# A change to a kernel

A Trainium2 kernel in raw Bass. Each change is traced through the code before it is run; then its result is given, and at the end why.

## The inputs

The reference program's inputs, by name, type and shape:

~~~text
L0_attn_x: float32 [4, 1024, 128]
L0_attn_Wq: float32 [128, 128]
L0_attn_bq: float32 [128]
L0_attn_Wk: float32 [128, 128]
L0_attn_bk: float32 [128]
L0_attn_Wv: float32 [128, 128]
L0_attn_bv: float32 [128]
L0_attn_Wo: float32 [128, 128]
L0_attn_bo: float32 [128]
L0_attn_layerscale: float32 [128]
L0_ffn_gate_w: float32 [8, 128]
L0_ffn_expert_bias: float32 [8]
L0_ffn_w_up: float32 [8, 512, 128]
L0_ffn_w_down: float32 [8, 128, 512]
~~~

## The kernel

This version passes the check below. Parts that the changes do not touch are left out, as marked.

~~~python
from contextlib import ExitStack
import numpy as np
import concourse.bass as bass
from concourse import mybir
F32 = mybir.dt.float32
F32R = mybir.dt.float32r
I32 = mybir.dt.int32
U32 = mybir.dt.uint32
ALU = mybir.AluOpType
ACT = mybir.ActivationFunctionType
AX = mybir.AxisListType
P = 128
LN_EPS = 1e-5
GATE_EPS = 1e-6
class Count:
    def __init__(self, sem):
        self.sem, self.n = sem, 0
    def up(self, ins):
        self.n += 1
        ins.then_inc(self.sem, 1)
    def settle(self, eng, ins):
        self.up(ins)
        eng.wait_ge(self.sem, self.n)
def build_program(nc, x, Wq, bq, Wk, bk, Wv, bv, Wo, bo, layerscale, gate_w, expert_bias, w_up, w_down, out):
    B, S, D = x.shape
    E, I, _ = w_up.shape
    assert D == P and S % 512 == 0 and I == 512
    BT = S // P
    NT = B * BT
    HALVES = 2
    HT = NT // HALVES
# ... lines 32 to 39 stand in the diff
    LOG_S = float(np.log(np.float32(S)))
    K_SCALE = float(1.0 / np.sqrt(np.float32(D)))
    xs = [nc.dram_tensor(f"sorted_x{h}", [FT * P, D], F32, kind="Internal").ap() for h in range(HALVES)]
    ys = [nc.dram_tensor(f"sorted_y{h}", [FT * P, D], F32, kind="Internal").ap() for h in range(HALVES)]
    x_t = x.rearrange("b (t p) d -> p (b t) d", p=P)
    out_t = out.rearrange("b (t p) d -> p (b t) d", p=P)
    with ExitStack() as ctx:
        def sb(name, shape, dt=F32):
            return ctx.enter_context(nc.sbuf_tensor(name, shape, dt))
        def sem(name):
            return ctx.enter_context(nc.semaphore(name))
        X = sb("X", [P, NT, D])
        XN2 = sb("XN2", [P, NT, D])
        wup_hi = sb("wup_hi", [P, E * I], F32R)
        wup_lo = sb("wup_lo", [P, E * I], F32R)
        wdn = sb("wdn", [P, E * IC * 2 * D], F32R)
# ... lines 56 to 59 left out
        w_o = sb("w_o", [P, P])
        b_row = sb("b_row", [P, 6, P])
# ... lines 62 to 65 left out
        ident = sb("ident", [P, P])
        ones = sb("ones", [P, P])
        before = sb("before", [P, P])
        zeros = sb("zeros", [P, 2, D])
        neg_log_s = sb("neg_log_s", [P, 1])
        xn = sb("xn", [P, BT, D])
# ... lines 72 to 76 left out
        QK = sb("QK", [P, BT, 2, P])
        V = sb("V", [P, 2, BT, D])
        probs = sb("probs", [P, 2, S])
# ... lines 80 to 86 stand in the diff
        mv_n = sb("mv_n", [P, BT, 2])
        ss_qk = sb("ss_qk", [P, 2, BT])
        ss_p = sb("ss_p", [P, BT])
        r_x = sb("r_x", [P, BT])
# ... lines 91 to 96 stand in the diff
        thr = sb("thr", [P, HT])
        tix = sb("tix", [P, FT])
        m1 = sb("m1", [P, HT])
# ... lines 100 to 114 left out
        exf = sb("exf", [P, FT])
        exp_packed = sb("exp_packed", [P, FT])
        experts = sb("experts", [P, HALVES, FT], I32)
# ... lines 118 to 140 stand in the diff
        up_loaded = [sem(f"up_loaded{i}") for i in range(2)]
        dn_loaded = [sem(f"dn_loaded{i}") for i in range(2)]
        cleared = sem("cleared")
# ... lines 144 to 147 left out
        act_drained = sem("act_drained")
        dve_drained = sem("dve_drained")
        scores_done = sem("scores_done")
        probs_ready = sem("probs_ready")
        pv_done = sem("pv_done")
        oT_ready = sem("oT_ready")
# ... lines 154 to 164 left out
        xn2_ready = sem("xn2_ready")
        exp_in = sem("exp_in")
        exp_out = sem("exp_out")
# ... lines 168 to 174 stand in the diff
        up_done = sem("up_done")
        hid_ready = sem("hid_ready")
        hT_done = sem("hT_done")
        hhi_ready = sem("hhi_ready")
# ... lines 179 to 203 stand in the diff
        NJ = B * BT
        for J in range(NJ):
            b, j = divmod(J, BT)
# ... lines 207 to 212 left out
            if b > HB and (b - 1) % HB == 0 and j == 1:
                plan.append(("step", J, ("rt", (b - 1) // HB - 1, 0)))
# ... lines 215 to 223 stand in the diff
        number = {s: n for n, s in enumerate(steps)}
        act_at, dve_at, na, nd = {}, {}, 0, 0
# ... lines 226 to 235 left out
        def _(sp):
# ... lines 237 to 243 left out
            for b in range(1, B):
                sp.dma_start(X[:, b * BT:(b + 1) * BT, :], x_t[:, b * BT:(b + 1) * BT, :]).then_inc(x_loaded[b], 16)
            sp.wait_ge(consts, 4)
            for h in range(HALVES):
                sp.dma_start(xs[h].rearrange("(p r) d -> p r d", p=P), zeros[:, 0:1, :].to_broadcast([P, FT, D])).then_inc(cleared, 16)
            for e in range(E):
                if e >= 2:
# ... lines 251 to 281 stand in the diff
        def _(pool):
            own = Count(s_pool)
# ... lines 284 to 297 left out
            def rsqrt(dst, src, scale, n):
                own.settle(pool, pool.tensor_scalar(nv[:, 0:n], src, scale, LN_EPS, ALU.mult, ALU.add))
                own.settle(pool, pool.tensor_scalar(dst.bitcast(I32), nv[:, 0:n].bitcast(I32), -0.5, float(0x5f3759df), ALU.mult, ALU.add))
                own.settle(pool, pool.tensor_scalar(nh[:, 0:n], nv[:, 0:n], -0.5, None, ALU.mult))
                for _ in range(3):
                    own.settle(pool, pool.tensor_tensor(ntm[:, 0:n], dst, nh[:, 0:n], ALU.mult))
                    own.settle(pool, pool.tensor_tensor(ntm[:, 0:n], dst, ntm[:, 0:n], ALU.mult))
                    own.settle(pool, pool.tensor_scalar(ntm[:, 0:n], ntm[:, 0:n], 1.5, None, ALU.add))
                    own.settle(pool, pool.tensor_tensor(dst, dst, ntm[:, 0:n], ALU.mult))
# ... lines 307 to 322 left out
            def scatter(h, t_from, t_to):
                if t_from == 0:
                    if h == 0:
                        pool.wait_ge(cleared, 16 * HALVES)
                    pool.wait_ge(xn2_ready, (h + 1) * HB)
                    pool.wait_ge(routed, h + 1)
                for t in range(t_from, t_to):
                    for k in range(TOPK):
                        pool.indirect_dma_start(xs[h][:, :], bass.IndirectOffsetOnAxis(ap=slots[:, h, k, t:t + 1], axis=0),
                                                XN2[:, h * HT + t, :], None).then_inc(scattered[h], 16)
# ... lines 333 to 343 stand in the diff
                                                bass.IndirectOffsetOnAxis(ap=slots[:, h, k, g * BT % HT + t:g * BT % HT + t + 1], axis=0)
                                                ).then_inc(gathered[g], 16)
# ... lines 346 to 348 left out
            for b in range(B):
# ... lines 350 to 359 left out
                if b == B - 1:
                    scatter(0, 3, HT)
# ... lines 362 to 369 stand in the diff
            def act_step(s):
                kind, b, g = s
                W = bank(s)
# ... lines 373 to 386 left out
                elif kind == "wd":
                    act.activation(wdn_parts(b)[:, :, 0, :], W.rearrange("p (c h) -> p c h", h=D), ACT.Copy).then_inc(act_drained, 1)
# ... lines 389 to 391 left out
            def scale_q(b):
                act.wait_ge(rk_ready, b + 1)
# ... lines 394 to 399 stand in the diff
                if what == "scores":
                    b, j = divmod(J, BT)
                    if J == 0:
                        act.wait_ge(consts, 4)
                    act.wait_ge(scores_done, J + 1)
                    if J >= 2:
                        act.wait_ge(pv_done, J - 1)
                    act.activation(probs[:, J % 2, :], psS[:, J % 2, :], ACT.Sigmoid, bias=neg_log_s[:, 0:1],
                                   scale=K_SCALE).then_inc(probs_ready, 1)
                elif what == "pv":
                    if J % BT == BT - 1:
                        act.wait_ge(pv_done, J + 1)
# ... lines 412 to 458 stand in the diff
            def split3(dst, lhs, rhs, start=True, stop=True):
                pe.matmul(dst, lhs[0], rhs[0], start=True, stop=False)
                pe.matmul(dst, lhs[0], rhs[1], start=False, stop=False)
                return pe.matmul(dst, lhs[1], rhs[0], start=False, stop=True)
            def pe_step(s):
                kind, b, g = s
                W = bank(s)
                if number[s] >= 2:
                    last = steps[number[s] - 2]
# ... lines 468 to 535 left out
            def pv(J):
                b, j = divmod(J, BT)
                pe.wait_ge(probs_ready, J + 1)
                if j == 0 and b > 0:
                    pe.wait_ge(oT_ready, b)
                for g in range(QG):
# ... lines 542 to 613 stand in the diff
            def stats(dst_mv, src, base_t):
                for t in range(BT):
                    ins = dve.bn_stats(bst[:, t, :], src[:, base_t + t, :])
                own.settle(dve, ins)
                for t in range(BT):
                    ins = dve.bn_aggr(dst_mv[:, t, :], bst[:, t, :])
                return ins
# ... lines 621 to 641 left out
            def centre(dst, src, i, width=P):
                own.settle(dve, dve.tensor_reduce(wsum[:, i:i + 1], src, AX.X, ALU.add))
                own.settle(dve, dve.tensor_scalar(wsum[:, i:i + 1], wsum[:, i:i + 1], -1.0 / P, None, ALU.mult))
                ins = dve.tensor_scalar(dst, src, wsum[:, i:i + 1], None, ALU.add)
                return ins
            def dve_step(s):
                kind, b, g = s
                W = bank(s)
# ... lines 650 to 652 left out
                if "A" in READERS[kind]:
                    dve.wait_ge(act_drained, act_at[s])
                cols = slice(g * 512, (g + 1) * 512)
                if kind == "wa":
                    dve.wait_ge(row_loaded, 16 * 6)
# ... lines 658 to 667 stand in the diff
                    own.settle(dve, centre(b_row[:, 1, :], b_row[:, 1, :], 5))
                    dve.engine_nop().then_inc(weights_ready, 1)
                    return
                if kind == "gt":
                    dve.tensor_copy(gate_T[:, :], W[:, 0:E]).then_inc(dve_drained, 1)
                elif kind == "qkv":
                    if g == 0 and b > 0:
                        dve.wait_ge(step_done, number[("kT", b - 1, 1)] + 1)
                        dve.wait_ge(rk_ready, b)
                        if b >= 2:
                            dve.wait_ge(pv_done, BT * (b - 1))
                    dve.tensor_tensor(QK[:, g, :, :], W[:, 0:2 * P].rearrange("p (a d) -> p a d", a=2), b_row[:, 0:2, :], ALU.add)
# ... lines 680 to 688 stand in the diff
                                      ).then_inc(dve_drained, 1)
                elif kind == "kT":
                    dve.tensor_tensor(kT_lo[:, b % 2, cols], W, kT_hi[:, b % 2, cols].bitcast(F32), ALU.subtract
                                      ).then_inc(dve_drained, 1)
                elif kind == "wd":
                    dve.tensor_tensor(wdn_parts(b)[:, :, 1, :], W.rearrange("p (c h) -> p c h", h=D), wdn_parts(b)[:, :, 0, :].bitcast(F32),
                                      ALU.subtract).then_inc(dve_drained, 1)
                elif kind == "wu":
                    e = slice(b * I, (b + 1) * I)
                    dve.tensor_tensor(wup_lo[:, e], W, wup_hi[:, e].bitcast(F32), ALU.subtract).then_inc(dve_drained, 1)
                elif kind == "pj":
                    bias = b_row[:, 3:4, :].to_broadcast([P, GT, D])
                    ins = dve.tensor_tensor(proj[:, g * GT:(g + 1) * GT, :], W.rearrange("p (t d) -> p t d", d=D), bias, ALU.add)
# ... lines 702 to 710 stand in the diff
                    ins = dve.tensor_tensor(L[:, b * BT:(b + 1) * BT, :], W[:, 0:BT * E].rearrange("p (t e) -> p t e", e=E), bias, ALU.add)
                    ins.then_inc(dve_drained, 1)
                    dve.wait_ge(dve_drained, dve_at[s])
# ... lines 714 to 716 left out
            def residual(b):
                dve.wait_ge(rp_ready, b + 1)
                for t in range(BT):
                    T = b * BT + t
                    ins = dve.scalar_tensor_tensor(out=X[:, T, :], in0=proj[:, t, :], scalar=r_p[:, t:t + 1], in1=X[:, T, :],
# ... lines 722 to 753 left out
            def route_slots(h, W):
# ... lines 755 to 767 left out
                own.settle(dve, dve.tensor_tensor(ext[:, :, :], endt[:, :].unsqueeze(1).to_broadcast([P, FT, E]),
                                                  tix[:, :].unsqueeze(2).to_broadcast([P, FT, E]), ALU.is_le))
# ... lines 770 to 777 stand in the diff
                own.settle(dve, dve.tensor_tensor(ra[:, :, :], ra[:, :, :], incl[:, :, :].rearrange("p e t -> p t e"), ALU.add))
                own.settle(dve, dve.tensor_tensor(ra[:, :, :], ra[:, :, :], over_t(base[:, :]), ALU.add))
                for k in range(TOPK):
                    own.settle(dve, dve.tensor_tensor(rb[:, :, :], ra[:, :, :], oh[k][:, :, :], ALU.mult))
# ... lines 782 to 787 stand in the diff
                if s is not None and s[0] == "nT" and s[2] == 0:
                    norm_n(s[1])
# ... lines 790 to 800 left out
                        residual(s[1])
                if what == "scores" and J % BT == 3 and J // BT + 2 < B:
# ... lines 803 to 879 stand in the diff
    import numpy as _np
    import concourse.bacc as _bacc
# ... lines 882 to 885 left out
    for name in _INS:
        a = _np.ascontiguousarray(inputs[name])
        arrays[f"in_{name}_dram"] = a
        args.append(nc.dram_tensor(f"in_{name}_dram", a.shape, _mybir.dt.from_np(a.dtype), kind="ExternalInput").ap())
    shape = inputs['L0_attn_x'].shape
    args.append(nc.dram_tensor("out_0_dram", shape, _mybir.dt.float32, kind="ExternalOutput").ap())
# ... lines 892 to 894 left out
~~~

## The check

Each version is built for the chip and then run in the instruction-level simulator with its race detector on. The run must end, and the outputs must be finite and agree with the reference within bounds. A version can fail by a data race, a semaphore race, a deadlock, NaN or inf, wrong values, a read of memory that it has not written, or a refusal by the build. The simulator fills memory that was never written with NaN and refuses most reads of bytes that still belong to an earlier tile.

## Change 1, to the kernel above

~~~diff
--- before.py
+++ after.py
@@ -32,8 +32,11 @@
     HB = B // HALVES
     TOPK = 2
     FT = (HT * P * TOPK + E * (P - 1)) // P
-    LOOPS = (FT - 4) // 2
-    AHEAD = 6
+    STEPS = FT + 3
+    PEEL = (13, 5)
+    UNROLL = 4
+    LOOPS = [(FT - 6 - n) // UNROLL for n in PEEL]
+    PACK = UNROLL + 3
     IC = I // P
     QG = S // 512
     GT = 512 // P
@@ -80,7 +83,7 @@
         oT = sb("oT", [P, S])
         proj = sb("proj", [P, BT, D])
         xn2T = xnT
-        scrap = sb("scrap", [P, P])
+        scrap = sb("scrap", [P, GT, P])
         L = sb("L", [P, NT, E])
         bst = sb("bst", [P, BT, 6])
         mv_x = sb("mv_x", [P, BT, 2])
@@ -91,6 +94,8 @@
         r_qk = sb("r_qk", [P, 2, BT])
         r_p = sb("r_p", [P, BT])
         r_n = sb("r_n", [P, BT])
+        mv_f = sb("mv_f", [P, BT, 2])
+        r_f = sb("r_f", [P, 2, BT])
         nv, nh, ntm = (sb(n, [P, 2 * BT]) for n in ("newton_v", "newton_h", "newton_t"))
         desc = sb("desc", [P, E])
         seg = sb("seg", [P, E * HT])
@@ -118,23 +123,23 @@
         gates = sb("gates", [P, HALVES, TOPK, HT])
         slots_f = sb("slots_f", [P, HT])
         slots = sb("slots", [P, HALVES, TOPK, HT], U32)
-        xin = sb("xin", [P, 2, D])
+        xin = sb("xin", [P, 4, D])
         xT_hi = sb("xT_hi", [P, 2, P], F32R)
         xT_lo = sb("xT_lo", [P, 2, P], F32R)
         hid = probs[:, 0, :].rearrange("p (a i) -> p a i", a=2)
         hT_hi = kT_hi[:, 0, :].rearrange("p (a i) -> p a i", a=2)
         hT_lo = kT_lo[:, 0, :].rearrange("p (a i) -> p a i", a=2)
-        yo = sb("yo", [P, 2, D])
+        yo = sb("yo", [P, 4, D])
         G = [QK, V[:, :, :, :].rearrange("p a t d -> p (a t d)").rearrange("p (t k d) -> p t k d", k=TOPK, d=D)]
         fo = proj
-        fz = oT[:, :].rearrange("p (t d) -> p t d", d=D)
+        fz = [oT[:, :].rearrange("p (t d) -> p t d", d=D), xn[:, :, :]]
         psS = ctx.enter_context(nc.psum_tensor("psS", [P, 2, S], F32))
         psO = ctx.enter_context(nc.psum_tensor("psO", [P, S], F32))
         psW = ctx.enter_context(nc.psum_tensor("psW", [P, 2, 512], F32))
         psU = psS[:, 0, :].rearrange("p (a n) -> p a n", a=2)
         psH = psS[:, 1, :].rearrange("p (a n) -> p a n", a=2)
-        psX = psO[:, :].rearrange("p (a n) -> p a n", a=2)
-        psY = psW
+        psX = psO[:, 0:P]
+        psY = psO[:, 512:512 + 2 * D]
         x_loaded = [sem(f"x_loaded{b}") for b in range(B)]
         w_loaded = sem("w_loaded")
         row_loaded = sem("row_loaded")
@@ -168,7 +173,7 @@
         chosen_ready = sem("chosen_ready")
         routed = sem("routed")
         scattered = [sem(f"scattered{h}") for h in range(HALVES)]
-        xin_loaded = [sem(f"xin_loaded{i}") for i in range(2)]
+        xin_loaded = [sem(f"xin_loaded{i}") for i in range(4)]
         xT_done = sem("xT_done")
         xhi_ready = sem("xhi_ready")
         xlo_ready = sem("xlo_ready")
@@ -179,25 +184,27 @@
         hlo_ready = sem("hlo_ready")
         down_done = sem("down_done")
         yo_ready = sem("yo_ready")
-        y_stored = [sem(f"y_stored{i}") for i in range(2)]
+        y_stored = [sem(f"y_stored{i}") for i in range(4)]
         gathered = [sem(f"gathered{g}") for g in range(NT // BT)]
         mixed0 = sem("mixed0")
-        f_in = sem("f_in")
-        f_norm = sem("f_norm")
-        g_free = sem("g_free")
+        mixed = sem("mixed")
+        f_stats = sem("f_stats")
+        rf_ready = sem("rf_ready")
+        f_scaled = sem("f_scaled")
+        f_added = sem("f_added")
         final_ready = sem("final_ready")
         stored = [sem(f"stored{g}") for g in range(NT // BT)]
         s_dve, s_act, s_pool = sem("dve_own"), sem("act_own"), sem("pool_own")
         def front(b):
-            return {0: [("xT", b, 0), ("xT", b, 1)],
-                    1: [("qkv", b, 0), ("qkv", b, 1)], 2: [("qkv", b, 2), ("qkv", b, 3)],
-                    3: [("qkv", b, 4), ("qkv", b, 5)], 4: [("qkv", b, 6), ("qkv", b, 7)],
-                    6: [("qT", b, 0), ("kT", b, 0)], 7: [("qT", b, 1), ("kT", b, 1)]}
+            return {0: [("xT", b, 0), ("xT", b, 1)], 1: [("qkv", b, t) for t in range(0, 3)],
+                    2: [("qkv", b, t) for t in range(3, 6)], 3: [("qkv", b, t) for t in range(6, BT)],
+                    5: [("qT", b, 0), ("kT", b, 0)], 6: [("qT", b, 1), ("kT", b, 1)]}
         def back(b):
-            return {2: [("pj", b, 0), ("pj", b, 1)], 5: [("nT", b, 0), ("nT", b, 1)], 6: [("lg", b, 0)]}
+            return {1: [("pj", b, 0)], 2: [("pj", b, 1)], 5: [("nT", b, 0)], 6: [("nT", b, 1)], 7: [("lg", b, 0)]}
         def weights_of(J):
-            e, odd = J // 4, J % 4
-            return [("wu", e, 0)] if odd == 1 else [("wd", e, 0)] if odd == 3 else []
+            b, j = divmod(J, BT)
+            n = {0: 0, 3: 1, 4: 2, 7: 3}.get(j)
+            return [] if n is None else [("wu" if n % 2 == 0 else "wd", 2 * b + n // 2, 0)]
         plan = [("setup", -1, s) for s in (("wa", 0, 0), ("gt", 0, 0))]
         for s in range(8):
             plan += [("step", -1, st) for st in front(0).get(s, [])]
@@ -215,9 +222,21 @@
             if J > 0:
                 plan.append(("pv", J - 1, None))
         plan.append(("pv", NJ - 1, None))
-        for s in range(8):
-            plan += [("step", NJ, st) for st in back(B - 1).get(s, [])]
-        plan.append(("step", NJ, ("rt", HALVES - 1, 0)))
+        beside = {1: [("pj", B - 1, 0)], 2: [("pj", B - 1, 1)], 8: [("nT", B - 1, 0)], 9: [("nT", B - 1, 1)],
+                  10: [("lg", B - 1, 0)], 12: [("rt", HALVES - 1, 0)]}
+        for i in range(PEEL[0]):
+            plan.append(("expert", i, None))
+            plan += [("step", NJ, st) for st in beside.get(i, [])]
+        def pieces(g):
+            return {0: ("mix", g, 0), 1: ("mix", g, 1), 2: ("stat", g, 0), 3: ("stat", g, 1), 5: ("norm", g, 0), 6: ("norm", g, 1),
+                    7: ("stat2", g, 0), 8: ("stat2", g, 1), 10: ("norm2", g, 0), 11: ("norm2", g, 1)}
+        GROUPS = NT // BT
+        FINAL_FROM = 17
+        final_beside = {}
+        for g in range(GROUPS // 2):
+            for n, piece in pieces(g).items():
+                final_beside.setdefault(FINAL_FROM + 12 * g + n, []).append(piece)
+        final_after = [piece for g in range(GROUPS // 2, GROUPS) for piece in pieces(g).values()]
         READERS = {"wa": "V", "gt": "V", "xT": "A", "qkv": "V", "qT": "AV", "kT": "AV", "pj": "V",
                    "nT": "A", "lg": "V", "wu": "AV", "wd": "AV", "rt": "V"}
         steps = [s for _, _, s in plan if s is not None]
@@ -251,31 +270,39 @@
                     sp.wait_ge(step_done, number[("wd", e - 2, 0)] + 1)
                 sp.dma_start(stage_up[:, e % 2, :, :], w_up[e].rearrange("(c p) h -> p c h", p=P)).then_inc(up_loaded[e % 2], 16)
                 sp.dma_start(stage_dn[:, e % 2, :], w_down[e]).then_inc(dn_loaded[e % 2], 16)
+            def store_final(g):
+                sp.wait_ge(final_ready, g + 1)
+                sp.dma_start(out_t[:, g * BT:(g + 1) * BT, :], fz[g % 2]).then_inc(stored[g], 16)
             for h in range(HALVES):
                 t0 = h * FT
                 sp.wait_ge(scattered[h], 16 * HT * TOPK)
-                for i in range(AHEAD):
-                    if t0 + i >= 2:
-                        sp.wait_ge(xT_done, t0 + i - 1)
-                    sp.dma_start(xin[:, (t0 + i) % 2, :], xs[h][i * P:(i + 1) * P, :]).then_inc(xin_loaded[(t0 + i) % 2], 16)
-                PAIRS = (FT - AHEAD) // 2
-                with sp.Fori(0, PAIRS) as k:
-                    for u in range(2):
-                        sp.wait_ge(yo_ready, k * 2 + (t0 + u + 1))
-                        sp.dma_start(ys[h][bass.ds(k * (2 * P) + u * P, P), :], yo[:, (t0 + u) % 2, :]).then_inc(y_stored[(t0 + u) % 2], 16)
-                        sp.wait_ge(xT_done, k * 2 + (t0 + u + AHEAD - 1))
-                        sp.dma_start(xin[:, (t0 + u + AHEAD) % 2, :], xs[h][bass.ds(k * (2 * P) + (u + AHEAD) * P, P), :]
-                                     ).then_inc(xin_loaded[(t0 + u + AHEAD) % 2], 16)
-                for i in range(2 * PAIRS, FT):
-                    sp.wait_ge(yo_ready, t0 + i + 1)
-                    sp.dma_start(ys[h][i * P:(i + 1) * P, :], yo[:, (t0 + i) % 2, :]).then_inc(y_stored[(t0 + i) % 2], 16)
-                    if i + AHEAD < FT:
-                        sp.wait_ge(xT_done, t0 + i + AHEAD - 1)
-                        sp.dma_start(xin[:, (t0 + i + AHEAD) % 2, :], xs[h][(i + AHEAD) * P:(i + AHEAD + 1) * P, :]
-                                     ).then_inc(xin_loaded[(t0 + i + AHEAD) % 2], 16)
-            for g in range(NT // BT):
-                sp.wait_ge(final_ready, g + 1)
-                sp.dma_start(out_t[:, g * BT:(g + 1) * BT, :], fz[:, :, :] if g % 2 == 0 else xn[:, :, :]).then_inc(stored[g], 16)
+                def load(i, k=0):
+                    t = t0 + i
+                    if i >= UNROLL or h > 0:
+                        sp.wait_ge(xT_done, UNROLL * k + t - UNROLL + 1)
+                    sp.dma_start(xin[:, t % 4, :], xs[h][bass.ds(UNROLL * P * k + i * P, P), :]).then_inc(xin_loaded[t % 4], 16)
+                def step(i, k=0):
+                    if i - 3 >= 0:
+                        sp.wait_ge(yo_ready, UNROLL * k + t0 + i - 2)
+                        sp.dma_start(ys[h][bass.ds(UNROLL * P * k + (i - 3) * P, P), :], yo[:, (t0 + i - 3) % 4, :]
+                                     ).then_inc(y_stored[(t0 + i - 3) % 4], 16)
+                    if i + 6 < FT:
+                        load(i + 6, k)
+                    if h == 1 and i >= PEEL[1]:
+                        for kind, g, half in final_beside.get(i, []):
+                            if kind == "norm2" and half == 1:
+                                store_final(g)
+                for i in range(6):
+                    load(i)
+                for i in range(PEEL[h]):
+                    step(i)
+                with sp.Fori(0, LOOPS[h]) as k:
+                    for u in range(UNROLL):
+                        step(PEEL[h] + u, k)
+                for i in range(PEEL[h] + UNROLL * LOOPS[h], STEPS):
+                    step(i)
+            for g in range(GROUPS // 2, GROUPS):
+                store_final(g)
             for g in range(NT // BT):
                 sp.wait_ge(stored[g], 16)
         @block.gpsimd
@@ -333,11 +360,10 @@
             def gather(g):
                 h = g * BT // HT
                 if g * BT % HT == 0:
-                    last = (h + 1) * FT
-                    pool.wait_ge(y_stored[0], 16 * ((last + 1) // 2))
-                    pool.wait_ge(y_stored[1], 16 * (last // 2))
+                    for r in range(4):
+                        pool.wait_ge(y_stored[r], 16 * len([t for t in range((h + 1) * FT) if t % 4 == r]))
                 if g >= 2:
-                    pool.wait_ge(g_free, g - 1)
+                    pool.wait_ge(mixed, 2 * (g - 1))
                 for t in range(BT):
                     for k in range(TOPK):
                         pool.indirect_dma_start(G[g % 2][:, t, k, :], None, ys[h][:, :],
@@ -362,8 +388,22 @@
             norm_p(B - 1)
             norm_n(B - 1)
             scatter(1, 0, HT)
-            for g in range(NT // BT):
-                gather(g)
+            def final_std(g, n):
+                pool.wait_ge(f_stats, 2 * g + n + 1)
+                rsqrt(r_f[:, 0, :], mv_f[:, :, 1], 1.0, BT)
+                own.settle(pool, pool.tensor_tensor(r_f[:, 1, :], mv_f[:, :, 0], r_f[:, 0, :], ALU.mult))
+                own.settle(pool, pool.tensor_scalar(r_f[:, 1, :], r_f[:, 1, :], -1.0, None, ALU.mult))
+                pool.engine_nop().then_inc(rf_ready, 1)
+            gather(0)
+            gather(1)
+            for g in range(GROUPS // 2):
+                final_std(g, 0)
+                final_std(g, 1)
+            gather(2)
+            gather(3)
+            for g in range(GROUPS // 2, GROUPS):
+                final_std(g, 0)
+                final_std(g, 1)
         @block.scalar
         def _(act):
             own = Count(s_act)
@@ -394,6 +434,42 @@
                 for t in range(BT):
                     ins = act.activation(QK[:, t, 0, :], QK[:, t, 0, :], ACT.Copy, scale=r_qk[:, 0, t:t + 1])
                 ins.then_inc(qs_ready, 1)
+            def expert_step(h, i, k=0):
+                t, k4 = h * FT + i, UNROLL * k
+                if 0 <= i < FT:
+                    act.wait_ge(up_done, k4 + t + 1)
+                    act.activation(hid[:, t % 2, :], psU[:, t % 2, :], ACT.Gelu).then_inc(hid_ready, 1)
+                if i + 2 < FT:
+                    act.wait_ge(xT_done, k4 + t + 3)
+                    act.activation(xT_hi[:, t % 2, :], psX, ACT.Copy).then_inc(xhi_ready, 1)
+                if 0 <= i - 1 < FT:
+                    act.wait_ge(hT_done, k4 + t)
+                    act.activation(hT_hi[:, (t - 1) % 2, :], psH[:, (t - 1) % 2, :], ACT.Copy).then_inc(hhi_ready, 1)
+            def first_tiles(h):
+                for i in range(-2, 0):
+                    expert_step(h, i)
+            def final_piece(kind, g, half):
+                h = g * BT // HT
+                tiles = range(half * BT // 2, (half + 1) * BT // 2)
+                if kind == "mix":
+                    if half == 0:
+                        act.wait_ge(gathered[g], 16 * BT * TOPK)
+                        if g > 0:
+                            act.wait_ge(f_scaled, 4 * (g - 1) + 2)
+                    for t in tiles:
+                        T = g * BT % HT + t
+                        ins = act.activation(fo[:, t, :], G[g % 2][:, t, 0, :], ACT.Copy, scale=gates[:, h, 0, T:T + 1])
+                    ins.then_inc(mixed0, 1)
+                elif kind in ("norm", "norm2"):
+                    n = int(kind == "norm2")
+                    if half == 0:
+                        act.wait_ge(rf_ready, 2 * g + n + 1)
+                        if n == 0 and g >= 2:
+                            act.wait_ge(stored[g - 2], 16)
+                    for t in tiles:
+                        src = fz[g % 2][:, t, :] if n else fo[:, t, :]
+                        ins = act.activation(fz[g % 2][:, t, :], src, ACT.Identity, bias=r_f[:, 1, t:t + 1], scale=r_f[:, 0, t:t + 1])
+                    ins.then_inc(f_scaled, 1)
             for what, J, s in plan:
                 if s is not None and s[0] == "qT" and s[2] == 0:
                     scale_q(s[1])
@@ -412,47 +488,28 @@
                         if J // BT > 0:
                             act.wait_ge(step_done, number[("pj", J // BT - 1, 1)] + 1)
                         act.activation(oT[:, :], psO[:, :], ACT.Copy).then_inc(oT_ready, 1)
+                elif what == "expert":
+                    if J == 0:
+                        first_tiles(0)
+                    expert_step(0, J)
                 elif s[0] == "rt":
                     route_exp(s[1])
                 else:
                     act_step(s)
-            def gelu(par, wait):
-                act.wait_ge(up_done, wait)
-                act.activation(hid[:, par, :], psU[:, par, :], ACT.Gelu).then_inc(hid_ready, 1)
-            def split_hi(par, wait):
-                act.wait_ge(xT_done, wait)
-                act.activation(xT_hi[:, par, :], psX[:, par, 0:P], ACT.Copy).then_inc(xhi_ready, 1)
-            def split_h(par, wait):
-                act.wait_ge(hT_done, wait)
-                act.activation(hT_hi[:, par, :], psH[:, par, :], ACT.Copy).then_inc(hhi_ready, 1)
             for h in range(HALVES):
-                t0 = h * FT
-                split_hi(t0 % 2, t0 + 1)
-                split_hi((t0 + 1) % 2, t0 + 2)
-                gelu(t0 % 2, t0 + 1)
-                split_hi(t0 % 2, t0 + 3)
-                gelu((t0 + 1) % 2, t0 + 2)
-                split_hi((t0 + 1) % 2, t0 + 4)
-                split_h(t0 % 2, t0 + 1)
-                with act.Fori(0, LOOPS) as k:
-                    for u in range(2):
-                        gelu((t0 + u) % 2, k * 2 + (t0 + u + 3))
-                        split_hi((t0 + u) % 2, k * 2 + (t0 + u + 5))
-                        split_h((t0 + u + 1) % 2, k * 2 + (t0 + u + 2))
-                for i in range(2 + 2 * LOOPS, FT + 1):
-                    if i < FT:
-                        gelu((t0 + i) % 2, t0 + i + 1)
-                    if i + 2 < FT:
-                        split_hi((t0 + i) % 2, t0 + i + 3)
-                    split_h((t0 + i - 1) % 2, t0 + i)
-            for g in range(NT // BT):
-                h = g * BT // HT
-                act.wait_ge(gathered[g], 16 * BT * TOPK)
-                if g > 0:
-                    act.wait_ge(f_in, 2 * g - 1)
-                for t in range(BT):
-                    ins = act.activation(fo[:, t, :], G[g % 2][:, t, 0, :], ACT.Copy, scale=gates[:, h, 0, g * BT % HT + t:g * BT % HT + t + 1])
-                ins.then_inc(mixed0, 1)
+                if h > 0:
+                    first_tiles(h)
+                    for i in range(PEEL[h]):
+                        expert_step(h, i)
+                with act.Fori(0, LOOPS[h]) as k:
+                    for u in range(UNROLL):
+                        expert_step(h, PEEL[h] + u, k)
+                for i in range(PEEL[h] + UNROLL * LOOPS[h], STEPS):
+                    expert_step(h, i)
+                    for piece in final_beside.get(i, []) if h == 1 else []:
+                        final_piece(*piece)
+            for piece in final_after:
+                final_piece(*piece)
         @block.tensor
         def _(pe):
             pe.wait_ge(consts, 5)
@@ -542,72 +599,83 @@
                     cols = slice(g * 512, (g + 1) * 512)
                     ins = pe.matmul(psO[:, cols], V[:, b % 2, j, :], probs[:, J % 2, cols], start=(j == 0), stop=(j == BT - 1))
                 ins.then_inc(pv_done, 1)
+            def turn_x(t, k, loads):
+                pe.wait_ge(xin_loaded[t % 4], 16 * k + loads)
+                if t > 0:
+                    pe.wait_ge(xlo_ready, UNROLL * k + t)
+                pe.transpose(psX, xin[:, t % 4, :], ident[:, :]).then_inc(xT_done, 1)
+            def up(t, k, off):
+                pe.wait_ge(xlo_ready, UNROLL * k + t + 1)
+                dst, w = psU[:, t % 2, :], bass.ds(off, I)
+                pe.matmul(dst, xT_hi[:, t % 2, :], wup_hi[:, w], start=True, stop=False)
+                pe.matmul(dst, xT_hi[:, t % 2, :], wup_lo[:, w], start=False, stop=False)
+                pe.matmul(dst, xT_lo[:, t % 2, :], wup_hi[:, w], start=False, stop=True).then_inc(up_done, 1)
+            def turn_h(t, k):
+                pe.wait_ge(hid_ready, UNROLL * k + t + 1)
+                for c in range(IC):
+                    ins = pe.transpose(psH[:, t % 2, c * P:(c + 1) * P], hid[:, t % 2, c * P:(c + 1) * P], ident[:, :])
+                ins.then_inc(hT_done, 1)
+            def down(t, k, off):
+                pe.wait_ge(hlo_ready, UNROLL * k + t + 1)
+                if t > 0:
+                    pe.wait_ge(yo_ready, UNROLL * k + t)
+                for c in range(IC):
+                    w = wdn[:, bass.ds(off * 2 + c * 2 * D, 2 * D)]
+                    pe.matmul(psY, hT_hi[:, t % 2, c * P:(c + 1) * P], w, start=(c == 0), stop=False)
+                    ins = pe.matmul(psY, hT_lo[:, t % 2, c * P:(c + 1) * P], w, start=False, stop=(c == IC - 1))
+                ins.then_inc(down_done, 1)
+            def expert_step(h, i, k, offs):
+                t = h * FT + i
+                if 0 <= i < FT:
+                    up(t, k, offs[1])
+                if i + 2 < FT:
+                    turn_x(t + 2, k, 16 * ((t + 2) // 4 + 1))
+                if 0 <= i - 3:
+                    down(t - 3, k, offs[0])
+                if 0 <= i - 1 < FT:
+                    turn_h(t - 1, k)
+            def offsets(h, i, n):
+                packed = pe.value_load(experts[0:1, h, bass.ds(i, 1)], min_val=0, max_val=E ** PACK - 1)
+                return [pe.snap(((packed >> (3 * u)) & (E - 1)) * I) for u in range(n)]
+            def peeled(h, i, known={}):
+                first = i - i % UNROLL
+                at = min(max(first - 3, 0), FT - 1)
+                if known.get("at") != (h, at):
+                    known["at"], known["offs"] = (h, at), offsets(h, at, min(PACK, FT - at))
+                o = known["offs"]
+                expert_step(h, i, 0, (o[i - 3 - at] if i >= 3 else None, o[i - at] if 0 <= i < FT else None))
+            def first_tiles(h):
+                pe.wait_ge(routed, h + 1)
+                if h == 0:
+                    pe.wait_ge(oT_ready, B)
+                    pe.wait_ge(probs_ready, NJ)
+                    pe.wait_ge(act_drained, act_at[("wd", E - 1, 0)])
+                    pe.wait_ge(dve_drained, dve_at[("wd", E - 1, 0)])
+                for i in range(-2, 0):
+                    expert_step(h, i, 0, None)
             for what, J, s in plan:
                 if what == "scores":
                     scores(J)
                 elif what == "pv":
                     pv(J)
+                elif what == "expert":
+                    if J == 0:
+                        first_tiles(0)
+                    peeled(0, J)
                 else:
                     pe_step(s)
-            def turn_x(par, xin_wait):
-                pe.wait_ge(xin_loaded[par], xin_wait)
-                pe.transpose(psX[:, par, 0:P], xin[:, par, :], ident[:, :]).then_inc(xT_done, 1)
-            def up(par, t1, off):
-                pe.wait_ge(xlo_ready, t1)
-                dst = psU[:, par, :]
-                pe.matmul(dst, xT_hi[:, par, :], wup_hi[:, bass.ds(off, I)], start=True, stop=False)
-                pe.matmul(dst, xT_hi[:, par, :], wup_lo[:, bass.ds(off, I)], start=False, stop=False)
-                pe.matmul(dst, xT_lo[:, par, :], wup_hi[:, bass.ds(off, I)], start=False, stop=True).then_inc(up_done, 1)
-            def turn_h(par, t1):
-                pe.wait_ge(hid_ready, t1)
-                for c in range(IC):
-                    ins = pe.transpose(psH[:, par, c * P:(c + 1) * P], hid[:, par, c * P:(c + 1) * P], ident[:, :])
-                ins.then_inc(hT_done, 1)
-            def down(par, t1, off):
-                pe.wait_ge(hlo_ready, t1)
-                for c in range(IC):
-                    w = wdn[:, bass.ds(off * 2 + c * 2 * D, 2 * D)]
-                    pe.matmul(psY[:, par, 0:2 * D], hT_hi[:, par, c * P:(c + 1) * P], w, start=(c == 0), stop=False)
-                    ins = pe.matmul(psY[:, par, 0:2 * D], hT_lo[:, par, c * P:(c + 1) * P], w, start=False, stop=(c == IC - 1))
-                ins.then_inc(down_done, 1)
             for h in range(HALVES):
-                t0 = h * FT
-                def offsets(i, n):
-                    packed = pe.value_load(experts[0:1, h, bass.ds(i, 1)], min_val=0, max_val=16 ** 4 - 1)
-                    return [pe.snap(((packed >> (4 * u)) & (E - 1)) * I) for u in range(n)]
-                pe.wait_ge(routed, h + 1)
-                if h == 0:
-                    pe.wait_ge(act_drained, act_at[steps[-1]])
-                    pe.wait_ge(dve_drained, dve_at[steps[-1]])
-                    pe.wait_ge(oT_ready, B)
-                    pe.wait_ge(probs_ready, NJ)
-                def fill(i):
-                    return 16 * ((t0 + i) // 2 + 1)
-                offs = offsets(0, 2)
-                turn_x(t0 % 2, fill(0))
-                turn_x((t0 + 1) % 2, fill(1))
-                up(t0 % 2, t0 + 1, offs[0])
-                turn_x(t0 % 2, fill(2))
-                up((t0 + 1) % 2, t0 + 2, offs[1])
-                turn_x((t0 + 1) % 2, fill(3))
-                turn_h(t0 % 2, t0 + 1)
-                with pe.Fori(0, LOOPS) as k:
-                    offs = offsets(k * 2, 4)
-                    for u in range(2):
-                        up((t0 + u) % 2, k * 2 + (t0 + u + 3), offs[u + 2])
-                        turn_x((t0 + u) % 2, k * 16 + fill(u + 4))
-                        down((t0 + u) % 2, k * 2 + (t0 + u + 1), offs[u])
-                        turn_h((t0 + u + 1) % 2, k * 2 + (t0 + u + 2))
-                last = 2 * LOOPS
-                offs = offsets(last, 4) + (offsets(FT - 1, 1) if FT - last > 4 else [])
-                for i in range(2 + last, FT + 2):
-                    if i < FT:
-                        up((t0 + i) % 2, t0 + i + 1, offs[i - last])
-                    if i + 2 < FT:
-                        turn_x((t0 + i) % 2, fill(i + 2))
-                    down((t0 + i - 2) % 2, t0 + i - 1, offs[i - 2 - last])
-                    if i - 1 < FT:
-                        turn_h((t0 + i - 1) % 2, t0 + i)
+                if h > 0:
+                    first_tiles(h)
+                    for i in range(PEEL[h]):
+                        peeled(h, i)
+                n = PEEL[h]
+                with pe.Fori(0, LOOPS[h]) as k:
+                    offs = offsets(h, k * UNROLL + (n - 3), PACK)
+                    for u in range(UNROLL):
+                        expert_step(h, n + u, k, (offs[u], offs[u + 3]))
+                for i in range(n + UNROLL * LOOPS[h], STEPS):
+                    peeled(h, i)
         @block.vector
         def _(dve):
             own = Count(s_dve)
@@ -658,10 +726,10 @@
                     own.settle(dve, centre(w_qkv[:, 0:P], W[:, 0:P], 0))
                     own.settle(dve, centre(w_qkv[:, P:2 * P], W[:, P:2 * P], 1))
                     own.settle(dve, dve.tensor_copy(w_qkv[:, 2 * P:3 * P], W[:, 2 * P:3 * P]))
-                    ins = dve.tensor_tensor(scrap[:, :], W[:, 3 * P:4 * P], b_row[:, 4, :], ALU.mult)
+                    ins = dve.tensor_tensor(scrap[:, 0, :], W[:, 3 * P:4 * P], b_row[:, 4, :], ALU.mult)
                     ins.then_inc(dve_drained, 1)
                     dve.wait_ge(dve_drained, dve_at[s])
-                    own.settle(dve, centre(w_o[:, :], scrap[:, :], 2))
+                    own.settle(dve, centre(w_o[:, :], scrap[:, 0, :], 2))
                     own.settle(dve, centre(b_row[:, 0, :], b_row[:, 0, :], 3))
                     own.settle(dve, dve.tensor_tensor(b_row[:, 3, :], b_row[:, 3, :], b_row[:, 4, :], ALU.mult))
                     own.settle(dve, centre(b_row[:, 3, :], b_row[:, 3, :], 4))
@@ -680,9 +748,11 @@
                     dve.tensor_tensor(V[:, b % 2, g, :], W[:, 2 * P:3 * P], b_row[:, 2, :], ALU.add).then_inc(dve_drained, 1)
                     dve.wait_ge(dve_drained, dve_at[s])
                     for a in range(2):
-                        own.settle(dve, dve.tensor_tensor_reduce(out=scrap[:, :], in0=QK[:, g, a, :], in1=QK[:, g, a, :], scale=1.0, scalar=0.0,
-                                                                 op0=ALU.mult, op1=ALU.add, accum_out=ss_qk[:, a, g:g + 1]))
+                        ins = dve.tensor_tensor_reduce(out=scrap[:, a, :], in0=QK[:, g, a, :], in1=QK[:, g, a, :], scale=1.0, scalar=0.0,
+                                                       op0=ALU.mult, op1=ALU.add, accum_out=ss_qk[:, a, g:g + 1])
+                    own.up(ins)
                     if g == BT - 1:
+                        dve.wait_ge(own.sem, own.n)
                         dve.engine_nop().then_inc(qk_stats, 1)
                 elif kind == "qT":
                     dve.tensor_tensor(qT_lo[:, b % 2, cols], W, qT_hi[:, b % 2, cols].bitcast(F32), ALU.subtract
@@ -702,9 +772,10 @@
                     ins.then_inc(dve_drained, 1)
                     dve.wait_ge(dve_drained, dve_at[s])
                     for t in range(g * GT, (g + 1) * GT):
-                        own.settle(dve, dve.tensor_tensor_reduce(out=scrap[:, :], in0=proj[:, t, :], in1=proj[:, t, :], scale=1.0, scalar=0.0,
+                        own.up(dve.tensor_tensor_reduce(out=scrap[:, t % GT, :], in0=proj[:, t, :], in1=proj[:, t, :], scale=1.0, scalar=0.0,
                                                        op0=ALU.mult, op1=ALU.add, accum_out=ss_p[:, t:t + 1]))
                     if g == QG - 1:
+                        dve.wait_ge(own.sem, own.n)
                         dve.engine_nop().then_inc(p_stats, 1)
                 elif kind == "lg":
                     bias = eb_row[:, :].unsqueeze(1).to_broadcast([P, BT, E])
@@ -770,8 +841,8 @@
                 own.settle(dve, dve.tensor_reduce(exf[:, :], ext[:, :, :], AX.X, ALU.add))
                 own.settle(dve, dve.tensor_scalar(exf[:, :], exf[:, :], float(E - 1), None, ALU.min))
                 own.settle(dve, dve.tensor_copy(exp_packed[:, :], exf[:, :]))
-                for u in range(1, 4):
-                    own.settle(dve, dve.scalar_tensor_tensor(out=exp_packed[:, 0:FT - u], in0=exf[:, u:FT], scalar=float(16 ** u),
+                for u in range(1, PACK):
+                    own.settle(dve, dve.scalar_tensor_tensor(out=exp_packed[:, 0:FT - u], in0=exf[:, u:FT], scalar=float(E ** u),
                                                              in1=exp_packed[:, 0:FT - u], op0=ALU.mult, op1=ALU.add))
                 own.settle(dve, dve.tensor_copy(experts[:, h, :], exp_packed[:, :]))
                 own.settle(dve, dve.tensor_tensor(incl[:, :, :], incl[:, :, :], tot[:, :, :], ALU.subtract))
@@ -782,6 +853,58 @@
                     own.settle(dve, dve.tensor_reduce(slots_f[:, :], rb[:, :, :], AX.X, ALU.add))
                     own.settle(dve, dve.tensor_copy(slots[:, h, k, :], slots_f[:, :]))
                 dve.engine_nop().then_inc(routed, 1)
+            def expert_step(h, i, k=0):
+                t, k4 = h * FT + i, UNROLL * k
+                if i + 2 < FT:
+                    dve.wait_ge(xhi_ready, k4 + t + 3)
+                    dve.tensor_tensor(xT_lo[:, t % 2, :], psX, xT_hi[:, t % 2, :].bitcast(F32), ALU.subtract).then_inc(xlo_ready, 1)
+                if 0 <= i - 3:
+                    dve.wait_ge(down_done, k4 + t - 2)
+                    if t - 3 >= 4:
+                        dve.wait_ge(y_stored[(t - 3) % 4], 16 * k + 16 * ((t - 3) // 4))
+                    dve.tensor_reduce(yo[:, (t - 3) % 4, :], psY.rearrange("p (a d) -> p d a", a=2), AX.X, ALU.add).then_inc(yo_ready, 1)
+                if 0 <= i - 1 < FT:
+                    par = (t - 1) % 2
+                    dve.wait_ge(hhi_ready, k4 + t)
+                    dve.tensor_tensor(hT_lo[:, par, :], psH[:, par, :], hT_hi[:, par, :].bitcast(F32), ALU.subtract).then_inc(hlo_ready, 1)
+            def first_tiles(h):
+                for i in range(-2, 0):
+                    expert_step(h, i)
+            def final_piece(kind, g, half):
+                h = g * BT // HT
+                T0 = g * BT
+                tiles = range(half * BT // 2, (half + 1) * BT // 2)
+                half_tiles = slice(half * BT // 2, (half + 1) * BT // 2)
+                fin = fz[g % 2]
+                if kind == "mix":
+                    dve.wait_ge(mixed0, 2 * g + half + 1)
+                    for t in tiles:
+                        T = T0 % HT + t
+                        ins = dve.scalar_tensor_tensor(out=fo[:, t, :], in0=G[g % 2][:, t, 1, :], scalar=gates[:, h, 1, T:T + 1],
+                                                       in1=fo[:, t, :], op0=ALU.mult, op1=ALU.add)
+                    ins.then_inc(mixed, 1)
+                elif kind in ("stat", "stat2"):
+                    n = int(kind == "stat2")
+                    src = fin if n else fo
+                    if n:
+                        dve.wait_ge(f_scaled, 4 * g + half + 1)
+                        dve.tensor_tensor(fin[:, half_tiles, :], fin[:, half_tiles, :], XN2[:, T0 + tiles[0]:T0 + tiles[-1] + 1, :],
+                                          ALU.add).then_inc(f_added, 1)
+                        dve.wait_ge(f_added, 2 * g + half + 1)
+                    else:
+                        dve.wait_ge(mixed, 2 * g + half + 1)
+                    for t in tiles:
+                        ins = dve.bn_stats(bst[:, t, :], src[:, t, :])
+                    own.settle(dve, ins)
+                    for t in tiles:
+                        ins = dve.bn_aggr(mv_f[:, t, :], bst[:, t, :])
+                    own.up(ins)
+                    if half == 1:
+                        dve.wait_ge(own.sem, own.n)
+                        dve.engine_nop().then_inc(f_stats, 1)
+                elif kind == "norm2" and half == 1:
+                    dve.wait_ge(f_scaled, 4 * g + 4)
+                    dve.tensor_tensor(fin, fin, X[:, T0:T0 + BT, :], ALU.add).then_inc(final_ready, 1)
             stats_x(0)
             norm_x(0)
             for what, J, s in plan:
@@ -803,77 +926,24 @@
                     stats_x(J // BT + 2)
                 if what == "scores" and J % BT == 7 and J // BT + 2 < B:
                     norm_x(J // BT + 2)
-            def split_lo(par, wait):
-                dve.wait_ge(xhi_ready, wait)
-                dve.tensor_tensor(xT_lo[:, par, :], psX[:, par, 0:P], xT_hi[:, par, :].bitcast(F32), ALU.subtract
-                                  ).then_inc(xlo_ready, 1)
-            def split_h(par, wait):
-                dve.wait_ge(hhi_ready, wait)
-                dve.tensor_tensor(hT_lo[:, par, :], psH[:, par, :], hT_hi[:, par, :].bitcast(F32), ALU.subtract
-                                  ).then_inc(hlo_ready, 1)
-            def take_y(par, wait, stored_before):
-                dve.wait_ge(down_done, wait)
-                if stored_before is not None:
-                    dve.wait_ge(y_stored[par], stored_before)
-                dve.tensor_reduce(yo[:, par, :], psY[:, par, 0:2 * D].rearrange("p (a d) -> p d a", a=2), AX.X, ALU.add
-                                  ).then_inc(yo_ready, 1)
+                if what == "expert":
+                    if J == 0:
+                        first_tiles(0)
+                    expert_step(0, J)
             for h in range(HALVES):
-                t0 = h * FT
-                split_lo(t0 % 2, t0 + 1)
-                split_lo((t0 + 1) % 2, t0 + 2)
-                split_lo(t0 % 2, t0 + 3)
-                split_lo((t0 + 1) % 2, t0 + 4)
-                split_h(t0 % 2, t0 + 1)
-                first = 2 if h == 0 else 0
-                for i in range(2, 2 + first):
-                    split_lo((t0 + i) % 2, t0 + i + 3)
-                    take_y((t0 + i) % 2, t0 + i - 1, None)
-                    split_h((t0 + i - 1) % 2, t0 + i)
-                with dve.Fori(first // 2, LOOPS) as k:
-                    for u in range(2):
-                        split_lo((t0 + u) % 2, k * 2 + (t0 + u + 5))
-                        take_y((t0 + u) % 2, k * 2 + (t0 + u + 1), k * 16 + 16 * ((t0 + u) // 2))
-                        split_h((t0 + u + 1) % 2, k * 2 + (t0 + u + 2))
-                for i in range(2 + 2 * LOOPS, FT + 2):
-                    if i + 2 < FT:
-                        split_lo((t0 + i) % 2, t0 + i + 3)
-                    take_y((t0 + i) % 2, t0 + i - 1, 16 * ((t0 + i - 2) // 2))
-                    if i - 1 < FT:
-                        split_h((t0 + i - 1) % 2, t0 + i)
-            def rsqrt(dst, src, n):
-                own.settle(dve, dve.tensor_scalar(nv[:, 0:n], src, 1.0, LN_EPS, ALU.mult, ALU.add))
-                own.up(dve.tensor_scalar(dst.bitcast(I32), nv[:, 0:n].bitcast(I32), -0.5, float(0x5f3759df), ALU.mult, ALU.add))
-                own.settle(dve, dve.tensor_scalar(nh[:, 0:n], nv[:, 0:n], -0.5, None, ALU.mult))
-                for _ in range(3):
-                    own.settle(dve, dve.tensor_tensor(ntm[:, 0:n], dst, nh[:, 0:n], ALU.mult))
-                    own.settle(dve, dve.tensor_tensor(ntm[:, 0:n], dst, ntm[:, 0:n], ALU.mult))
-                    own.settle(dve, dve.scalar_tensor_tensor(out=dst, in0=ntm[:, 0:n], scalar=1.5, in1=dst, op0=ALU.add, op1=ALU.mult))
-            for g in range(NT // BT):
-                h = g * BT // HT
-                T0 = g * BT
-                fin = fz if g % 2 == 0 else xn
-                dve.wait_ge(mixed0, g + 1)
-                for t in range(BT):
-                    ins = dve.scalar_tensor_tensor(out=fo[:, t, :], in0=G[g % 2][:, t, 1, :], scalar=gates[:, h, 1, T0 % HT + t:T0 % HT + t + 1],
-                                                   in1=fo[:, t, :], op0=ALU.mult, op1=ALU.add)
-                ins.then_inc(g_free, 1)
-                dve.wait_ge(g_free, g + 1)
-                own.settle(dve, stats(mv_n, fo, 0))
-                rsqrt(r_n[:, :], mv_n[:, :, 1], BT)
-                if g >= 2:
-                    dve.wait_ge(stored[g - 2], 16)
-                for t in range(BT):
-                    ins = dve.tensor_scalar(fin[:, t, :], fo[:, t, :], mv_n[:, t, 0:1], r_n[:, t:t + 1], ALU.subtract, ALU.mult)
-                ins.then_inc(f_in, 1)
-                dve.wait_ge(f_in, 2 * g + 1)
-                own.settle(dve, dve.tensor_tensor(fin[:, :, :], fin[:, :, :], XN2[:, T0:T0 + BT, :], ALU.add))
-                own.settle(dve, stats(mv_n, fin, 0))
-                rsqrt(r_n[:, :], mv_n[:, :, 1], BT)
-                for t in range(BT):
-                    ins = dve.tensor_scalar(fin[:, t, :], fin[:, t, :], mv_n[:, t, 0:1], r_n[:, t:t + 1], ALU.subtract, ALU.mult)
-                ins.then_inc(f_in, 1)
-                dve.wait_ge(f_in, 2 * g + 2)
-                dve.tensor_tensor(fin[:, :, :], fin[:, :, :], X[:, T0:T0 + BT, :], ALU.add).then_inc(final_ready, 1)
+                if h > 0:
+                    first_tiles(h)
+                    for i in range(PEEL[h]):
+                        expert_step(h, i)
+                with dve.Fori(0, LOOPS[h]) as k:
+                    for u in range(UNROLL):
+                        expert_step(h, PEEL[h] + u, k)
+                for i in range(PEEL[h] + UNROLL * LOOPS[h], STEPS):
+                    expert_step(h, i)
+                    for piece in final_beside.get(i, []) if h == 1 else []:
+                        final_piece(*piece)
+            for piece in final_after:
+                final_piece(*piece)
 _INS = ['L0_attn_x', 'L0_attn_Wq', 'L0_attn_bq', 'L0_attn_Wk', 'L0_attn_bk', 'L0_attn_Wv', 'L0_attn_bv', 'L0_attn_Wo',
         'L0_attn_bo', 'L0_attn_layerscale', 'L0_ffn_gate_w', 'L0_ffn_expert_bias', 'L0_ffn_w_up', 'L0_ffn_w_down']
 def kernel(**inputs):
~~~

### Trace

1. The diff in order.
- Constants: STEPS, PEEL (13, 5), UNROLL 4, LOOPS per half, PACK; AHEAD goes.
- SBUF: scrap [P,GT,P]; new mv_f and r_f; xin and yo grow to 4 slots; fz becomes [oT view, xn].
- PSUM: psX and psY move to the two banks of psO.
- Semaphores: four xin_loaded and y_stored each; f_in, f_norm and g_free replaced by mixed, f_stats, rf_ready, f_scaled, f_added.
- Plan: front, back, weights_of, 13 "expert" entries with steps beside them, pieces, final_beside, final_after.
- SP: load/step/store_final. Pool: gather waits, final_std. ACT: expert_step, final_piece. PE: turn_x, up, turn_h, down, offsets, peeled. DVE: unsettled reduces, PACK packing, expert_step, final_piece.

2. Numbers. `J % BT == 7` and the split of front into tiles 0..BT-1 fit BT=8, S=1024. `packed >> (3 * u)` with mask E-1 gives E=8. weights_of names experts 2b and 2b+1, so B=4, as gather(0)..gather(3) agrees. NT=32, HT=16. FT=(16*128*2+8*127)//128 = 5112//128 = 39. STEPS=42. LOOPS=[(39-6-13)//4, (39-6-5)//4]=[5, 7]. Half 0: peel 0..12, loop 13..32, tail 33..41. Half 1: peel 0..4, loop 5..32, tail 33..41.

3. Packing. PACK=7, maximum 8^7-1=2097151, below 2^24, so the VectorE float arithmetic keeps it exact. In the loop, offsets starts at n-3+4k; `offs[u]` is tile n+u-3 and `offs[u+3]` is tile n+u. At h=0, k=4, u=3: the start is 26, tile 29 for down and tile 32 for up. In the tail at i=33, first=32 and at=29: o has 7 entries, indices 1 and 4. At i=41: first=40, at=37, n=2, index 1 is tile 38. These agree.

4. xin slots. Does load overwrite a tile not yet turned? load of t waits `xT_done >= t-3`, that is tiles 0..t-4 turned, and t-4 is the slot's previous user. turn_x for t=4 waits 16*(4//4+1)=32 on slot 0, the second load. In the loop both the wait and the fill advance by one load (16) per trip. Closed.

5. psX, one buffer. turn_x(t) waits `xlo_ready >= t`, so DVE has read tile t-1 out, and DVE waited for xhi_ready, so ACT has also read it. psY sits in the other bank; down(t) waits `yo_ready >= t`. The old owner psO is released by `pe.wait_ge(oT_ready, B)` in first_tiles. No two engines meet in a bank there.

6. psU, psH and operands. Up(t) overwrites the slot of t-2: turn_h(t-2), earlier on PE, waited `hid_ready >= t-1`, after that Gelu read. turn_h(t-1) overwrites the psH slot of t-3; down(t-3), just before it, waited `hlo_ready >= t-2`. ACT rewrites xT_hi slot t%2 only after xT_done t+3, issued behind up(t), and the Trainium skill (TensorE page) says matmuls complete in program order. hT_hi is rewritten after hT_done t, behind down(t-3). All hold.

7. yo slots. DVE writing tile T waits `y_stored[T%4] >= 16*(T//4)`, the earlier stores of that slot. SP stores after yo_ready T+1. For h=1, i=3: T=39, slot 3, 16*9=144, stores of 3,7,...,35 are nine. Agrees.

8. Does every final piece get issued? `FINAL_FROM + 12 * g + n` places group 0 at steps 17..28: mix 17, 18; stat 19, 20; norm 22, 23; stat2 24, 25; norm2 27, 28. Group 1: mix 29, 30; stat 31, 32; norm 34, 35; stat2 36, 37; norm2 39, 40. `final_after` holds only groups 2 and 3.

9. Who emits them? ACT: the peel of half 1 calls only expert_step, the Fori body calls only `expert_step(h, PEEL[h] + u, k)`, and the only reader of final_beside is `for i in range(PEEL[h] + UNROLL * LOOPS[h], STEPS)`, which starts at 5+28=33. DVE has the same range. So all of group 0, and group 1's mix and stat, are issued by neither engine. SP's loop calls step with i=5..8, whose final_beside is empty, so store_final(0) is not emitted; at i=40 store_final(1) is.

10. Does a later wait need them? Pool after gather(0) and gather(1) runs final_std(0,0): `pool.wait_ge(f_stats, 1)`. Only DVE's stat and stat2 raise f_stats. The first DVE pieces present are at i=36: stat2, group 1, half 0, which waits `f_scaled >= 4*1+0+1 = 5`. Only ACT raises f_scaled. ACT's first piece is at i=34: norm, group 1, half 0, which waits `rf_ready >= 3`. rf_ready comes only from Pool's final_std, which stands at f_stats 1. The chain closes: Pool on DVE, DVE on ACT, ACT on Pool. ACT and DVE stop in the tail, so PE and SP stop too.

11. Could something fail earlier? The DVE reduces now use separate scrap slots, and before g+1 reuses them DVE waits on a later dve_drained increment; the Trainium skill calls that queue strict FIFO. Steps beside the experts use psW, no longer psY. SBUF grows by about 1.5 KiB for scrap, 2 KiB for xin and yo, and small statistics; the total cannot be formed from the printed lines. PE value loads and snaps are more numerous, but no printed line shows a limit.

12. Weighing. The missing pieces follow from constants and apply on every schedule: the run should reach the tail of half 1 and stop with f_stats, rf_ready and f_scaled all at 0. An earlier refusal over registers or a race over scrap is only possible. The forecast is a deadlock.

Verdict before the run: it deadlocks (chance of passing: 4 in 100).

### Result

The version deadlocked.

~~~text
DeadlockException: Deadlock detected!
simulate(): machine quiescent with 32 timeline(s) still parked — deadlock:
  core 0 I-1238: parked on SemWait { wait: SyncWait { sync_type: semaphore, id: 163, ant_name: Some("f_stats"), wait_mode: sem_ge_imm, wait_value: Some(1), wait_reg: None }, receive_overhead_ns: 35 }
  core 0 I-2124: parked on SemWait { wait: SyncWait { sync_type: semaphore, id: 164, ant_name: Some("rf_ready"), wait_mode: sem_ge_imm, wait_value: Some(3), wait_reg: None }, receive_overhead_ns: 8 }
[cut]
~~~

## Trying a fix

Steps 9 and 10 found it: Pool is parked on `f_stats` 1 and ACT on `rf_ready` 3 (the message is cut). Half 1's Fori must end where `FINAL_FROM` starts; shortening it in `LOOPS` supplies every piece to ACT, DVE and SP alike.

~~~diff
--- before.py
+++ after.py
@@ -36,5 +36,6 @@
     PEEL = (13, 5)
     UNROLL = 4
-    LOOPS = [(FT - 6 - n) // UNROLL for n in PEEL]
+    FINAL_FROM = 17
+    LOOPS = [(FT - 6 - PEEL[0]) // UNROLL, (FINAL_FROM - PEEL[1]) // UNROLL]
     PACK = UNROLL + 3
     IC = I // P
@@ -232,5 +233,4 @@
                     7: ("stat2", g, 0), 8: ("stat2", g, 1), 10: ("norm2", g, 0), 11: ("norm2", g, 1)}
         GROUPS = NT // BT
-        FINAL_FROM = 17
         final_beside = {}
         for g in range(GROUPS // 2):
~~~

LOOPS becomes [5, 3], so half 1 loops over steps 5 to 16 and the unrolled tail takes 17 to 41. ACT and DVE issue both groups in order, and SP stores group 0 at step 28 with loads already issued through tile 34 of the half. The PE tail regroups from 17 with start 13 and indices 1 and 4. The remaining risks are PE registers for more snaps and races in final pieces that never ran; their printed waits appear to close. Chance of passing: 85 in 100.

The patched version passed the check.

The run confirms that the count in `LOOPS` lets the kernel end with right values; the patched version was not run on a chip. The patch cures the fault and gives up four of half 1's seven loop trips, so 16 more steps are unrolled. "must end where `FINAL_FROM` starts" is too strong: fewer trips would do, and so would issuing groups 0 and 1 through `final_after`, with their `store_final` calls on SP moved behind the steps too, which gives up their overlap with the expert steps.

## Why change 1 failed

The rule comes from the code: a wait needs an issued increment, and a piece of group 0 or 1 is issued only at a step whose code looks `final_beside` up. Before the change, ACT and DVE ran every group in a plain `for g in range(NT // BT)` after the expert loops, so no piece depended on a step number.

A chip would hang too, since every instruction that raises `f_stats` stands behind waits that cannot pass while Pool is stopped there.

The trace in hindsight. Steps 8 and 9 decided it: they set the piece numbers 17 to 40 against a tail that starts at 33. Step 10 named both waits of the message.

Step 10 names DVE's first piece at step 36 but not where DVE parks. By the code that is one step earlier, in `expert_step(1, 35)`, on `xhi_ready` 77, since ACT stopped at 76. The failing run shows that the build accepted the kernel, which settles step 11's doubts about registers and SBUF space for that version; the pass settles them for the patched version. The remark on `psW` rests partly on lines left out.

To carry over. When work is attached to step numbers and part of those steps moves into a hardware loop, check that each attached number falls in a range whose code looks the table up, and that every engine which waits on that work has its increment issued.
